# A change to a kernel

A Trainium2 kernel in raw Bass for eight cores. Each change is traced through the code before it is run; then its result is given, and at the end why.

## The inputs

From the reference program:

~~~python
kernel_name = 'mk_decoder_preln_d1_seqx_r8_8889a7'
~~~

The reference program's inputs, by name, type and shape, before any split over the cores:

~~~text
x: float32 [8, 256, 256]
ctx_2048: float32 [8, 1601, 256]
L0_attn_Wq: float32 [256, 2048]
L0_attn_Wk: float32 [256, 512]
L0_attn_Wv: float32 [256, 512]
L0_attn_Wo: float32 [2048, 256]
L0_xattn_q_w: float32 [256, 256]
L0_xattn_q_b: float32 [256]
L0_xattn_k_w: float32 [256, 256]
L0_xattn_k_b: float32 [256]
L0_xattn_v_w: float32 [256, 256]
L0_xattn_v_b: float32 [256]
L0_xattn_k_img_w: float32 [256, 256]
L0_xattn_k_img_b: float32 [256]
L0_xattn_v_img_w: float32 [256, 256]
L0_xattn_v_img_b: float32 [256]
L0_xattn_o_w: float32 [256, 256]
L0_xattn_o_b: float32 [256]
L0_xattn_norm_q_w: float32 [256]
L0_xattn_norm_k_w: float32 [256]
L0_xattn_norm_k_img_w: float32 [256]
L0_ffn_Wr: float32 [256, 8]
L0_ffn_Wg: float32 [8, 256, 256]
L0_ffn_Wu: float32 [8, 256, 256]
L0_ffn_Wd: float32 [8, 256, 256]
~~~

## The kernel

This version passes the check below. Parts that the changes do not touch are left out, as marked.

~~~python
import concourse.bass as bass
from concourse import mybir
from contextlib import ExitStack
F32 = mybir.dt.float32
BF16 = mybir.dt.bfloat16
F32R = mybir.dt.float32r
I32 = mybir.dt.int32
ALU = mybir.AluOpType
ACT = mybir.ActivationFunctionType
X_AXIS = mybir.AxisListType.X
P = 128
CORES, S, D = 8, 256, 256
NT = S // P
FT = D // P
LN_EPS, RMS_EPS = 1e-5, 1e-6
HQ, HKV, HD, WIN = 16, 4, 128, 64
NBLK = S // WIN
NSTEP = NBLK * 2
P_RING = 4
NH, XD = 16, 16
N_TXT, N_IMG = 1344, 257
NKEY = N_TXT + N_IMG
KT_TILES = -(-NKEY // P)
LAST = NKEY - (KT_TILES - 1) * P
MIX = N_TXT // P
HALF = N_TXT - MIX * P
NG = 4
GH = NH // NG
PHASES = [(g, qt) for qt in range(NT) for g in range(NG)]
NPH = len(PHASES)
NPAIR = NPH // 2
PSTEPS = -(-KT_TILES // 2)
XSTEP = NPH * PSTEPS
PARTS = [(0, 0), (1, 0), (2, 0), (0, 1), (1, 1), (0, 2), (1, 2)]
QSLOT = [(0, 3), (3, 5), (5, 7)]
NPART = len(PARTS)
KROWS = XD * NPART
XROWS = KROWS + 2
TOPROW = XD * (NPART - 1)
MAXN = N_TXT // 3
MAX_CHUNKS = [(0, MAXN), (MAXN, MAXN), (2 * MAXN, MAXN), (N_TXT, N_IMG)]
NCHK = len(MAX_CHUNKS)
NO_SCORE = -3e38
XP_RING = 3
KW_RING = 3
CHUNKS = [(0, 2), (2, 4), (4, 6), (6, 8), (8, 10), (10, 11), (11, 13)]
NCH = len(CHUNKS)
NORM_BATCHES = [(0, 6), (6, 13)]
VW = XD + 1
E, F = 8, 256
W_OWN = 4
W_RAW = 2
NEWTON = 3
def kinds_of(t):
    return [(0, 0, P)] if t < MIX else [(0, 0, HALF), (1, HALF, P)] if t == MIX else [(1, 0, key_count(t))]
def chunk_of(t):
    return next((j, t - t0) for j, (t0, t1) in enumerate(CHUNKS) if t0 <= t < t1)
def v_slots(t):
    return (t,) if t < MIX else (MIX, MIX + 1) if t == MIX else (t + 1,)
def key_count(t):
    return LAST if t == KT_TILES - 1 else P
def chunk_keys(j):
    return CHUNKS[j][0] * P, min(CHUNKS[j][1] * P, NKEY)
def key_kinds(j):
    k0, k1 = chunk_keys(j)
    return [(w, max(k0, a), min(k1, b)) for w, a, b in ((0, 0, N_TXT), (1, N_TXT, NKEY)) if max(k0, a) < min(k1, b)]
EARLY = 3
def maxima(ph):
    return [("mx", ph, h, c) for h in range(GH) for c in range(NCHK)]
def step_tiles(s):
    i = s % PSTEPS
    return range(2 * i, min(2 * i + 2, KT_TILES))
FRONT = [(("ak", 0), 0), (("ak", 1), 1), (("aq", 0), 1), (("aq", 1), 1), (("ak", 2), 1), (("ak", 3), 2), (("vt", 0), 1), (("vt", 1), 0),
         (("aq", 2), 1), (("aq", 3), 2), (("aq", 4), 1), (("kind",), 0), (("aq", 5), 1), (("aq", 6), 0), (("aq", 7), 0)]
class Context:
    def __init__(self):
        self.made, self.squared = 0, 0
        self.after = [(6, g) for g in ([("kr", 0)], [], [("sc", 0)], [("kt", 0), ("sc", 1), ("ks", 0)],
                                       [("kp", 0), ("kt", 1), ("sc", 2), ("ks", 1)], [("kp", 1), ("kt", 2), ("ks", 2)])]
        self.after += [(13, g) for g in ([("kr", 1), ("kp", 2)], [], [("sc", 3)], [("kt", 3), ("sc", 4)],
                                         [("ks", 3), ("kt", 4), ("sc", 5)], [("ks", 4), ("kt", 5), ("kp", 3), ("sc", 6)],
                                         [("ks", 5), ("kt", 6), ("kp", 4)], [("ks", 6), ("kp", 5)],
                                         [("kp", 6), ("krow",)] + [("kd", g) for g in range(NG)])]
    def product(self):
        t = self.made
        self.made += 1
        j, i = chunk_of(t)
        last = t + 1 == CHUNKS[j][1]
        return [("kv", t)] + self.squares(t) + ([("ct", j + 2)] if last and j + 2 < NCH else [])
    def squares(self, until):
        out = [("sq", t) for t in range(self.squared, until)]
        self.squared = until
        return out
    def next(self):
        if not self.after or self.after[0][0] > self.made:
            return []
        need, group = self.after.pop(0)
        return (self.squares(need) if self.squared < need else []) + group
def schedule():
    context = Context()
    ev = [("ln",), ("ct", 0)] + context.product() + [("xt",), ("ct", 1)]
    for e, keys in FRONT:
        for _ in range(keys):
            ev += context.product()
        ev += [e] + context.next()
    early = maxima(0)
    def some(n):
        return [early.pop(0) for _ in range(min(n, len(early)))]
    behind = {3: [("o", 0, 0), ("o", 0, 1)], 4: [("o", 0, 2), ("o", 0, 3), ("x1", 0)], 5: [("xa", 0), ("xT", 0)], 6: [("q", 0), ("qsq", 0)],
              7: [("qr", 0)]}
    for i in range(-2, NSTEP):
        ev += [("n", i)] if i >= 0 else []
        ev += [("s", i + 2)] if i + 2 < NSTEP else []
        ev += [("v", i - 1)] if i == 4 else []
        ev += [("e", i + 1)] if 0 <= i + 1 < NSTEP else []
        ev += [("t", i)] if i >= 0 else []
        ev += [("v", i - 1)] if i >= 1 and i != 4 else []
        ev += context.next() + behind.get(i, [])
    while context.after:
        ev += context.next()
    ev += [("v", NSTEP - 1), ("o", 1, 0), ("qx", 0, 0)] + some(4) + [("o", 1, 1)] + some(4) + [("qx", 0, 1), ("o", 1, 2)] + some(len(early))
    ev += [("mred", 0), ("o", 1, 3), ("mpost", 0)] + maxima(1)[:EARLY] + [("x1", 1), ("wd", 0), ("wd", 1), ("wrd",)]
    mid = {s: [] for s in range(XSTEP)}
    end = {s: [] for s in range(XSTEP + 1)}
    for ph in range(1, NPH):
        s0, s1 = max(0, PSTEPS * (ph - 1) - 2), PSTEPS * ph - 2
        units = maxima(ph)[EARLY if ph == 1 else 0:]
        for i, e in enumerate(units):
            at, part = divmod(i * (s1 - s0) * 3 // len(units), 3)
            (mid if part == 0 else end)[s0 + at].append(e)
        end[s1 - 1] += [("mred", ph)]
        end[s1] += [("mpost", ph)]
    for at, steps in ((1, [("qx", 0, 2)]), (2, [("xa", 1)]), (3, [("xT", 1), ("xb", 0)]), (4, [("q", 1), ("qsq", 1)]), (6, [("qx", 0, 3), ("xb", 1)]),
                      (8, [("qr", 1)])):
        end[at] += steps
    for g in range(NG):
        end[11 + 2 * g] += [("qx", 1, g)]
    for o in range(NPAIR - 1):
        mid[2 * PSTEPS * (o + 1) + 2] += [("otr", o)]
    for at, steps in ((31, [("atr", 0)]), (32, [("oproj", 0), ("ln3", 0)]), (36, [("ln3a", 0)]), (37, [("cT", 0)])):
        end[at] += steps
    for e, at in ((0, 9), (1, 18), (2, 26), (3, 34), (4, 43), (5, 48)):
        end[at] += [("ws", e), ("wd", e + W_RAW)]
    end[48] += [("wr",)]
    for s in range(XSTEP):
        ev += [("st", s)] + mid[s]
        if s:
            ev += [("pv", s - 1)]
        if s and s % (2 * PSTEPS) == 0:
            ev += [("oev", s // (2 * PSTEPS) - 1)]
        ev += end[s]
    ev += [("pv", XSTEP - 1), ("oev", NPAIR - 1), ("warm", 0, 3), ("otr", NPAIR - 1), ("warm", 0, 6), ("atr", 1), ("warm", 0, 2),
           ("oproj", 1), ("warm", 0, 18), ("ln3", 1), ("cT", 1), ("warm", 0, 3)]
    ev += [("gu", 0), ("router",), ("hi", 0), ("gates",)]
    for e in range(1, E - 1):
        ev += [("gu", e)] + ([("dn", e - 1)] if e < E - 2 else []) + [("hi", e)] + ([("ws", e + W_OWN + 1)] if e <= 2 else [])
    ev += [("gu", E - 1), ("dn", E - 3), ("hi", E - 1), ("dn", E - 2)] + [("dl", t) for t in range(NT)]
    return ev
SCHEDULE = schedule()
MISC1 = dict.fromkeys(("ct", "kv", "kt", "xT", "q", "qx", "mx"), (6, 7))
MISC3 = dict.fromkeys(("mx", "mpost", "xT", "q", "qx", "otr", "atr", "oproj", "cT"), (4, 5, 7))
BANKS = [MISC1 | dict.fromkeys(("xt", "ak", "aq", "vt", "v"), (4, 5)) | {"s": (0, 1), "t": (2, 3)},
         MISC1 | {"v": (4,), "o": (5,), "s": (0, 1), "t": (2, 3), "mx": (0, 1, 2, 3)},
         MISC3 | {"st": (0, 2), "gu": (0, 2), "router": (7,), "dn": (4, 5), "dl": (5, 0)}]
O_BANK = 6
def bank_uses():
    used, turn, place, stretch, before = [0] * 8, {}, {}, 0, None
# ... lines 168 to 172 left out
        banks = BANKS[stretch].get(e[0])
        if banks and e not in place:
# ... lines 175 to 180 left out
PLACE, USED_BEFORE = bank_uses()
def decoder_layer(nc, a, out):
    ctx = ExitStack()
    with ctx:
        def sb(name, shape, dt=F32, stack=ctx):
            return stack.enter_context(nc.sbuf_tensor(name, shape, dt))
        def sem(name):
            return ctx.enter_context(nc.semaphore(name))
        X = sb("X", [P, NT, D])
# ... lines 190 to 202 left out
        Vc = sb("Vc", [P, KT_TILES + 1, NH, VW])
        with ExitStack() as sk:
            ks01_made = sb("ks01_made", [P, 4 * NKEY], stack=sk)
            ks23_wq = sb("ks23_wq", [P, 4 * NKEY], stack=sk)
        w3p = []
        for i in range(2):
            w3p += [sb(f"w3p{W_OWN + 2 * i + k}", [P, 2, 3, FT, F], F32R) for k in range(2)]
            sb(f"w3p_rest{i}", [P, 4 * NKEY - 4 * 3 * FT * F])
        KS = [m[:, :].bitcast(BF16).rearrange("p (g h n) -> p g h n", g=2, h=4) for m in (ks01_made, ks23_wq)]
        QS = sb("QS", [P, NG, 4, S], BF16)
        xq_w = sb("xq_w", [P, FT, D])
        xq_b = sb("xq_b", [P, D])
        norm_q = sb("norm_q", [P, D])
        xn = sb("xn", [P, NT, D])
        qraw = sb("qraw", [P, NT, D])
        qres = xn
        qparts = sb("qparts", [P, NT, NH, XROWS], BF16)
        qpart = qparts[:, :, :, 0:KROWS].rearrange("p u h (i d) -> p u h i d", d=XD)
        sumsq_q = sb("sumsq_q", [P, NT])
        q_rstd = sb("q_rstd", [P, NT])
        xmax = sb("xmax", [P, NPH, GH, 2, NCHK - 1])
        junk = sb("junk", [P, D])
        with ExitStack() as sa:
            XT = sb("XT", [P, FT, S], stack=sa)
            xT = XT
            made = ks01_made
            at = [k * FT * 2 * D for k in range(6)]
# ... lines 230 to 233 left out
            XN = made[:, at[5]:at[5] + NT * D].rearrange("p (t n) -> p t n", t=NT)
# ... lines 235 to 239 left out
            VT = wv_vt[:, FT * HKV * HD:].rearrange("p (h n) -> p h n", h=HKV)
            kw = wv_vt[:, 0:KW_RING * FT * 2 * P].rearrange("p (r f n) -> p r f n", r=KW_RING, f=FT)
            wo = sb("wo", [P, HQ, D], stack=sa)
            QT = sb("QT", [P, NBLK, HQ, WIN], stack=sa)
            KT = sb("KT", [P, HKV, S], stack=sa)
            V = sb("V", [P, 3, HKV * HD], stack=sa)
            PA = sb("PA", [P, P_RING, 512], stack=sa)
            PT = sb("PT", [P, 2, 512], stack=sa)
            OT = sb("OT", [P, HQ, S], stack=sa)
# ... lines 249 to 259 left out
        with ExitStack() as sc:
# ... lines 261 to 266 left out
            PX = sb("PX", [P, XP_RING, 2, 512], stack=sc)
            Osb = sb("Osb", [P, 2, S], stack=sc)
            attn = sb("attn", [P, NT, D], stack=sc)
            oinv = sb("oinv", [P, 2, 2, 4], stack=sc)
            otmp = sb("otmp", [P, 2, 64], stack=sc)
            wr = sb("wr", [P, FT, E], stack=sc)
# ... lines 273 to 284 left out
        psum = ctx.enter_context(nc.psum_tensor("psum", [P, 8, 512], F32))
# ... lines 286 to 308 left out
        qsq_done, q_parts, q_copied = sem("qsq_done"), sem("q_parts"), sem("q_copied")
        mneg_ready = sem("mneg_ready")
        pv_done, o_evac, o_scaled = sem("pv_done"), sem("o_evac"), sem("o_scaled")
# ... lines 312 to 319 left out
        def wait_full(eng, *e):
            b, n = PLACE[e]
            eng.wait_ge(bank_full[b], n + 1)
        def wait_read(eng, *e):
            b, n = PLACE[e]
            eng.wait_ge(bank_free[b], n + 1)
        def wait_all_read(eng, steps):
            last = {}
            for e in steps:
                b, n = PLACE[e]
                last[b] = max(last.get(b, 0), n + 1)
            for b, n in sorted(last.items()):
                eng.wait_ge(bank_free[b], n)
        def link_on(eng, semaphore):
            count = [0]
            def link(ins):
                count[0] += 1
                ins.then_inc(semaphore, 1)
                eng.wait_ge(semaphore, count[0])
            return link
        @block.sync
        def _(sp):
            def load_heads(w, n, h0, h1, done):
                sp.dma_start(w[:, :, h0 * HD:h1 * HD],
                             a[n][:, h0 * HD:h1 * HD].rearrange("(f p) n -> p f n", p=P)).then_inc(done, 16)
            def wt(name):
                return a[name].rearrange("(f p) n -> p f n", p=P)
            c_ = a["ctx"]
            def load_text(t0, t1, done):
                sp.dma_start(ctxk[:, t0:t1, :], c_[N_IMG + t0 * P:N_IMG + t1 * P, :].rearrange("(t p) d -> p t d", p=P)).then_inc(done, 16)
            def load_kv(i, s):
                sp.dma_start(xkv_w[i][:, :, 0:D], wt(f"wT_k{s}")).then_inc(load_xkv[i], 16)
                sp.dma_start(xkv_w[i][:, :, D:2 * D], wt(f"wT_v{s}")).then_inc(load_xkv[i], 16)
            def load_kv_bias(i, s):
                sp.dma_start(xkv_b[i][:, 0:D], a[f"L0_xattn_k{s}_b"].partition_broadcast(P)).then_inc(load_kvb[i], 16)
                sp.dma_start(xkv_b[i][:, D:2 * D], a[f"L0_xattn_v{s}_b"].partition_broadcast(P)).then_inc(load_kvb[i], 16)
# ... lines 356 to 386 left out
            for e in SCHEDULE:
                kind_, arg = e[0], e[1:]
                if kind_ == "krow":
                    sp.wait_ge(kind_cast, 1)
                    wait_all_read(sp, [("kv", t) for t in range(KT_TILES)])
                    wait_all_read(sp, [("ak", k) for k in range(2)])
                    sp.wait_ge(k_split, NCH)
                    for half in range(2):
                        sp.dma_start(KS[half][KROWS:XROWS, :, :, :].rearrange("p g h n -> p (g h) n"),
                                     kind.unsqueeze(1).to_broadcast([2, NH // 2, NKEY])).then_inc(kind_rows, 16)
                elif kind_ == "kd":
                    g = arg[0]
                    half, r = divmod(g, 2)
                    for i, (pk, _) in enumerate(PARTS):
                        sp.dma_start(KS[half][XD * i:XD * (i + 1), r, :, :], kp[64 * r:64 * r + 64, pk, half, :]).then_inc(ks_loaded[g], 16)
                elif kind_ == "wrd":
                    sp.dma_start(wr[:, :, :], a["L0_ffn_Wr"].rearrange("(f p) n -> p f n", p=P)).then_inc(load_r, 16)
                    sp.dma_start(tri[:, :, :], a["c_tri"]).then_inc(load_r, 16)
                elif kind_ == "wd":
# ... lines 406 to 418 left out
        @block.tensor
        def _(pe):
            def product(dst, stationary, moving, first, last):
                for k, (s_, m_) in enumerate(((0, 0), (0, 1), (1, 0))):
                    mm = pe.matmul(dst, stationary(s_), moving(m_), start=first and k == 0, stop=last and k == 2)
                return mm
            def project(dst, w, head):
                for f in range(FT):
                    mm = pe.matmul(dst, w[:, f, head * HD:(head + 1) * HD], XT[:, f, :], start=(f == 0), stop=(f == FT - 1))
                return mm
            pe.wait_ge(load_ident, 16)
            OBv = bank[O_BANK].rearrange("p (k q) -> p k q", k=2)
            for e in SCHEDULE:
# ... lines 432 to 438 left out
                if kind_ == "warm":
                    b, n = arg
                    wait_read(pe, "st", XSTEP - 2)
                    for k in range(n):
                        pe.matmul(bank[b], identb[:, :], identb[:, :].unsqueeze(1).to_broadcast([P, 4, P]), start=True, stop=True)
# ... lines 444 to 449 left out
                elif kind_ == "ak":
                    k = arg[0]
                    if k == 0:
                        wait_read(pe, "xt")
                    pe.wait_ge(load_k if k < 2 else load_v, 16)
                    for u in range(2):
                        mm = project(dst[:, u * S:(u + 1) * S], wk if k < 2 else wv, 2 * (k % 2) + u)
# ... lines 457 to 514 left out
                elif kind_ == "ct":
                    j = arg[0]
                    pe.wait_ge(ctx_loaded[(0, 1, 2, 2, 2, 3, 3)[j]], 64 if j >= 5 else 16)
                    for f in range(FT):
                        for i, t in enumerate(range(*CHUNKS[j])):
# ... lines 520 to 550 left out
                elif kind_ == "q":
                    u = arg[0]
                    pe.wait_ge(load_xq, 48)
                    wait_read(pe, "xT", u)
                    for f in range(FT):
                        mm = pe.matmul(dst[:, 0:D], xT[:, f, u * P:(u + 1) * P], xq_w[:, f, :], start=(f == 0), stop=(f == FT - 1))
                    mm.then_inc(done, 1)
                elif kind_ == "qx":
                    u, g = arg
                    pe.wait_ge(q_copied, 3 * (u + 1))
                    for h in range(4):
                        mm = pe.matmul(dst[0:KROWS, h * P:(h + 1) * P], qparts[:, u, GH * g + h, 0:KROWS], identb[:, :], start=True, stop=True)
                    mm.then_inc(done, 1)
                elif kind_ == "mx":
                    ph, h, c = arg
                    g, qt = PHASES[ph]
                    if (h, c) == (0, 0):
                        pe.wait_ge(ks_loaded[g], 16 * NPART)
                        wait_read(pe, "qx", qt, g)
                    k0, kn = MAX_CHUNKS[c]
                    pe.matmul(dst[:, 0:kn], QS[0:KROWS, g, h, qt * P:(qt + 1) * P], KS[g // 2][0:KROWS, g % 2, h, k0:k0 + kn],
                              start=True, stop=True).then_inc(done, 1)
                elif kind_ == "mpost":
                    g, qt = PHASES[arg[0]]
                    pe.wait_ge(mneg_ready, arg[0] + 1)
                    for h in range(GH):
                        mm = pe.matmul(dst[TOPROW:XROWS, h * P:(h + 1) * P], qparts[:, qt, GH * g + h, TOPROW:XROWS], identb[:, :],
                                       start=True, stop=True, tile_position=(0, TOPROW))
                    mm.then_inc(done, 1)
                elif kind_ == "st":
                    s = arg[0]
                    g, qt = PHASES[s // PSTEPS]
                    if s < 2:
                        pe.wait_ge(bank_free[b + 1], USED_BEFORE[b + 1])
                    if s == 0:
                        pe.wait_ge(kind_rows, 32)
                    if s % PSTEPS == 0:
                        wait_read(pe, "mpost", s // PSTEPS)
                    for k, t in enumerate(step_tiles(s)):
                        kn = key_count(t)
                        for h in range(GH):
                            mm = pe.matmul(psum[0:kn, b + k, h * P:(h + 1) * P], KS[g // 2][0:XROWS, g % 2, h, t * P:t * P + kn],
                                           QS[0:XROWS, g, h, qt * P:(qt + 1) * P], start=True, stop=True)
                    mm.then_inc(done, 1)
                elif kind_ == "pv":
                    s = arg[0]
                    ph = s // PSTEPS
                    g = PHASES[ph][0]
                    if s == 0:
                        pe.wait_ge(bank_free[O_BANK], USED_BEFORE[O_BANK])
                        wait_all_read(pe, [("kv", k) for k in range(KT_TILES)])
                    if s and s % (2 * PSTEPS) == 0:
                        pe.wait_ge(o_evac, ph // 2)
                    wait_read(pe, "st", s)
                    for k, t in enumerate(step_tiles(s)):
                        kn = key_count(t)
                        for v in v_slots(t):
                            for h in range(GH):
                                mm = pe.matmul(OBv[32 * h:32 * h + VW, v // (MIX + 1), (g % 2) * P:(g % 2 + 1) * P], Vc[0:kn, v, GH * g + h, :],
                                               PX[0:kn, s % XP_RING, k, h * P:(h + 1) * P], start=(v == 0), stop=(v == KT_TILES),
                                               skip_group_check=True, tile_position=(0, 32 * h))
                    mm.then_inc(pv_done, 1)
                elif kind_ == "otr":
                    pe.wait_ge(o_evac, arg[0] + 1)
                    for kd in range(2):
                        for gg in range(2):
                            o = (2 * kd + gg) * P
                            mm = pe.transpose(dst[:, o:o + P], Osb[:, kd, gg * P:(gg + 1) * P], ident[:, :])
                    mm.then_inc(done, 1)
                elif kind_ == "atr":
                    u = arg[0]
                    wait_all_read(pe, [("otr", 2 * u), ("otr", 2 * u + 1)])
                    for f in range(FT):
                        mm = pe.transpose(dst[:, f * P:(f + 1) * P], attn[:, u, f * P:(f + 1) * P], ident[:, :])
                    mm.then_inc(done, 1)
                elif kind_ == "oproj":
                    u = arg[0]
                    pe.wait_ge(load_xo, 32)
                    wait_read(pe, "atr", u)
                    for f in range(FT):
                        mm = pe.matmul(dst[:, 0:D], attnT[:, f, u * P:(u + 1) * P], xo_w[:, f, :], start=(f == 0), stop=(f == FT - 1))
# ... lines 632 to 645 left out
                elif kind_ == "gu":
                    ex = arg[0]
                    if ex == 0:
                        wait_all_read(pe, [("cT", u) for u in range(NT)])
                    pe.wait_ge(w_lo, ex + 1)
                    for j in range(2):
# ... lines 652 to 672 left out
        def _(act):
# ... lines 674 to 676 left out
            for e in SCHEDULE:
# ... lines 678 to 705 left out
                elif kind_ == "t":
                    i = arg[0]
                    wait_full(act, *e)
                    if i >= 2:
                        wait_full(act, "v", i - 2)
                    act.activation(PT[:, i % 2, :], src, ACT.Copy).then_inc(done, 1)
                elif kind_ == "ct":
                    k0, k1 = chunk_keys(arg[0])
                    wait_full(act, *e)
                    act.activation(ctxT[:, arg[0] % 2, :, 0:k1 - k0], src_f[:, :, 0:k1 - k0], ACT.Copy).then_inc(done, 1)
                elif kind_ == "sq":
                    t = arg[0]
                    kn = key_count(t)
                    wait_read(act, "kv", t)
                    if t:
                        act.wait_ge(sq_done, t)
                    act.activation(junk[0:kn, :], ctxk[0:kn, t, :], ACT.Square, accum_out=sumsq[0:kn, t:t + 1]).then_inc(sq_done, 1)
                elif kind_ == "kt":
                    j = arg[0]
# ... lines 725 to 733 left out
                elif kind_ == "kp":
                    j = arg[0]
                    k0, k1 = chunk_keys(j)
                    wait_read(act, "kt", j)
                    act.activation(kp[:, 1, :, k0:k1], kw[:, j % KW_RING, :, 0:k1 - k0], ACT.Copy).then_inc(k_second, 1)
                elif kind_ == "xT":
                    u = arg[0]
                    wait_full(act, *e)
                    act.activation(xT[:, :, u * P:(u + 1) * P], src[:, 0:D].rearrange("p (f n) -> p f n", f=FT), ACT.Copy).then_inc(done, 1)
                elif kind_ == "qsq":
                    u = arg[0]
                    wait_read(act, "q", u)
                    if u == 0:
                        act.wait_ge(sq_done, KT_TILES)
                    else:
                        act.wait_ge(qsq_done, u)
                    act.activation(junk[:, :], qraw[:, u, :], ACT.Square, accum_out=sumsq_q[:, u:u + 1]).then_inc(qsq_done, 1)
                elif kind_ == "qr":
                    u = arg[0]
                    for i, (s0, s1) in enumerate(QSLOT):
                        act.wait_ge(q_parts, 3 * u + i + 1)
                        act.activation(qpart[:, u, :, s0 + 1:s1, :],
                                       qpart[:, u, :, s0:s0 + 1, :].to_broadcast([P, NH, s1 - s0 - 1, XD]), ACT.Copy).then_inc(q_copied, 1)
                elif kind_ == "qx":
                    u, g = arg
                    wait_full(act, *e)
                    act.activation(QS[0:KROWS, g, :, u * P:(u + 1) * P], src[0:KROWS, :].rearrange("p (h n) -> p h n", h=4),
                                   ACT.Copy).then_inc(done, 1)
                elif kind_ == "mpost":
                    g, qt = PHASES[arg[0]]
                    wait_full(act, *e)
                    act.activation(QS[TOPROW:XROWS, g, :, qt * P:(qt + 1) * P], src[TOPROW:XROWS, :].rearrange("p (h n) -> p h n", h=GH),
                                   ACT.Copy).then_inc(done, 1)
                elif kind_ == "st":
                    s = arg[0]
                    nt, kn = len(step_tiles(s)), key_count(step_tiles(s)[-1])
                    wait_full(act, *e)
                    if s >= XP_RING:
                        act.wait_ge(pv_done, s - XP_RING + 1)
                    act.activation(PX[0:kn, s % XP_RING, 0:nt, :], psum[0:kn, b:b + nt, :], ACT.Exp, scale=float(XD) ** -0.5).then_inc(done, 1)
                elif kind_ == "oev":
                    o = arg[0]
                    act.wait_ge(pv_done, 2 * PSTEPS * (o + 1))
                    if o:
                        wait_full(act, "otr", o - 1)
                    act.activation(Osb[:, :, :], bank[O_BANK].rearrange("p (k q) -> p k q", k=2), ACT.Copy).then_inc(o_evac, 1)
                elif kind_ == "atr":
                    wait_full(act, *e)
                    act.activation(attnT[:, :, arg[0] * P:(arg[0] + 1) * P], src[:, 0:D].rearrange("p (f n) -> p f n", f=FT), ACT.Copy).then_inc(done, 1)
                elif kind_ == "wr":
                    act.wait_ge(load_r, 32)
                    act.activation(wrp[:, 0, :, :], wr[:, :, :], ACT.Copy).then_inc(wr_split, 1)
                elif kind_ == "ws" and arg[0] >= W_OWN + 2:
                    ex = arg[0]
                    act.wait_ge(load_w[ex % W_RAW], 48 * (ex // W_RAW + 1))
                    wait_full(act, "st", XSTEP - 1)
                    act.activation(w3p[ex][:, 0, :, :, :], w3[:, ex % W_RAW, :, :, :], ACT.Copy).then_inc(w_late, 1)
                elif kind_ == "cT":
                    wait_full(act, *e)
                    act.activation(XT3[:, 0, :, arg[0] * P:(arg[0] + 1) * P], src[:, 0:D].rearrange("p (f n) -> p f n", f=FT), ACT.Copy).then_inc(c_xhi, 1)
                elif kind_ == "router":
                    act.wait_ge(c_shift, 1)
# ... lines 796 to 800 left out
                elif kind_ == "hi":
                    ex = arg[0]
                    wait_read(act, "gu", ex)
                    if ex >= 2:
                        wait_full(act, "dn", ex - 2)
                    act.activation(hT[:, ex % 2, 0, :, :], hf[:, ex % 2, :].rearrange("p (m n) -> p m n", m=FT), ACT.Copy).then_inc(c_hhi, 1)
        @block.vector
        def _(dve):
            link = link_on(dve, chain)
            def inverse_root(src, scale, eps, n, result):
# ... lines 811 to 815 left out
                for k in range(NEWTON):
# ... lines 817 to 824 left out
                    link(dve.scalar_tensor_tensor(out=result if k == NEWTON - 1 else y, in0=t, scalar=1.5, in1=y,
                                                  op0=ALU.add, op1=ALU.mult))
            def layer_norm(tiles, dst):
                t0, t1 = tiles[0], tiles[-1] + 1
                for t in tiles:
                    ins = dve.bn_stats(stats[:, t, :], X[:, t, :])
                link(ins)
                for t in tiles:
                    ins = dve.bn_aggr(meanvar[:, t, :], stats[:, t, :])
                link(ins)
                inverse_root(meanvar[:, t0:t1, 1], 1.0, LN_EPS, len(tiles), rstd[:, t0:t1])
                for t in tiles:
                    ins = dve.tensor_scalar(dst[:, t, :], X[:, t, :], meanvar[:, t, 0:1], rstd[:, t:t + 1], ALU.subtract, ALU.mult)
                return ins
# ... lines 839 to 841 left out
            for e in SCHEDULE:
# ... lines 843 to 925 left out
                elif kind_ == "q":
                    u = arg[0]
                    wait_full(dve, *e)
                    dve.tensor_tensor(qraw[:, u, :], src[:, 0:D], xq_b[:, :], ALU.add).then_inc(done, 1)
                elif kind_ == "qr":
                    u = arg[0]
# ... lines 932 to 937 left out
                    link(dve.scalar_tensor_tensor(out=qraw[:, u, :], in0=qraw[:, u, :], scalar=q_rstd[:, u:u + 1], in1=norm_q[:, :],
                                                  op0=ALU.mult, op1=ALU.mult))
                    dve.tensor_copy(part[0], raw).then_inc(q_parts, 1)
                    dve.wait_ge(q_parts, 3 * u + 1)
                    link(dve.tensor_tensor(res, raw, part[0], ALU.subtract))
                    dve.tensor_copy(part[1], res).then_inc(q_parts, 1)
                    dve.wait_ge(q_parts, 3 * u + 2)
                    dve.tensor_tensor(part[2], res, part[1], ALU.subtract).then_inc(q_parts, 1)
                elif kind_ == "mx":
                    ph, h, c = arg
                    w, i = divmod(c, NCHK - 1)
                    wait_full(dve, *e)
                    dve.tensor_reduce(xmax[:, ph, h, w, i:i + 1], src[:, 0:MAX_CHUNKS[c][1]], X_AXIS, ALU.max).then_inc(done, 1)
                elif kind_ == "mred":
                    ph = arg[0]
                    g, qt = PHASES[ph]
                    wait_all_read(dve, maxima(ph))
                    dve.tensor_reduce(qparts[:, qt, GH * g:GH * (g + 1), KROWS:XROWS], xmax[:, ph, :, :, :], X_AXIS, ALU.max,
                                      negate=True).then_inc(mneg_ready, 1)
                elif kind_ == "otr":
                    qt, half = divmod(arg[0], 2)
                    wait_full(dve, *e)
                    ov = src.rearrange("p (k g h d) -> p k g h d", k=2, g=2, h=4)
                    link(dve.reciprocal(oinv[:, :, :, :], ov[:, :, :, :, XD]))
                    scaled = [otmp.rearrange("p g (h d) -> p g h d", h=4), ov[:, 1, :, :, 0:XD]]
                    for kd in range(2):
                        ins = dve.tensor_tensor(scaled[kd], ov[:, kd, :, :, 0:XD], oinv[:, kd, :, :].unsqueeze(3).to_broadcast([P, 2, 4, XD]), ALU.mult)
                    ins.then_inc(o_scaled, 1)
                    dve.wait_ge(o_scaled, arg[0] + 1)
                    dve.tensor_tensor(attn[:, qt, P * half:P * (half + 1)].rearrange("p (g h d) -> p g h d", g=2, h=4), scaled[1], scaled[0],
                                      ALU.add).then_inc(done, 1)
                elif kind_ == "oproj":
                    u = arg[0]
                    wait_full(dve, *e)
                    dve.wait_ge(x_biased, u + 1)
                    dve.tensor_tensor(X[:, u, :], X[:, u, :], src[:, 0:D], ALU.add).then_inc(done, 1)
                elif kind_ == "ln3":
                    u = arg[0]
                    wait_read(dve, "oproj", u)
                    if u:
                        layer_norm([u], XN3).then_inc(c_xn, 1)
# ... lines 979 to 990 left out
                elif kind_ == "router":
                    wait_full(dve, *e)
                    lv = src[:, 0:NT * E].rearrange("p (t e) -> p t e", e=E)
                    link(dve.tensor_reduce(top[:, :], lv, X_AXIS, ALU.max))
                    dve.tensor_tensor(logit[:, :, :], lv, top[:, :].unsqueeze(2).to_broadcast([P, NT, E]), ALU.subtract).then_inc(c_shift, 1)
                elif kind_ == "gates":
                    dve.wait_ge(c_exp, 1)
# ... lines 998 to 1037 left out
        def _(pool):
            link = link_on(pool, pool_chain)
            def inverse_root(src, scale, eps, y):
                n = y.shape[1]
                v, t = (k[:, 0:n] for k in pool_newton)
                link(pool.tensor_scalar(v, src, scale, eps, ALU.mult, ALU.add))
                link(pool.tensor_tensor(y, v, minus_half[:, 0:n], ALU.pow))
                link(pool.tensor_tensor(t, y, y, ALU.mult))
                link(pool.tensor_tensor(t, t, v, ALU.mult))
                link(pool.tensor_scalar(t, t, -0.5, 1.5, ALU.mult, ALU.add))
                return pool.tensor_tensor(y, y, t, ALU.mult)
            link(pool.memset(minus_half[:, :], -0.5))
            pool.memset(Vc[:, :, :, :], 1.0).then_inc(v_init, 1)
            pool.wait_ge(v_init, 1)
            pool.memset(Vc[HALF:P, MIX, :, :], 0.0).then_inc(v_init, 1)
            pool.wait_ge(v_init, 2)
            pool.memset(Vc[0:HALF, MIX + 1, :, :], 0.0).then_inc(v_init, 1)
            pool.wait_ge(load_ident, 16)
            pool.wait_ge(load_mask, 16)
# ... lines 1057 to 1060 left out
            for e in SCHEDULE:
# ... lines 1062 to 1079 left out
                elif kind_ == "xb":
                    u = arg[0]
                    pool.wait_ge(b_xn, u + 1)
                    pool.wait_ge(load_xo, 32)
                    pool.tensor_tensor(X[:, u, :], X[:, u, :], xo_b[:, :], ALU.add).then_inc(x_biased, 1)
                elif kind_ == "ln3" and arg[0] == 0:
                    pool.wait_ge(c_stats, 1)
                    inverse_root(meanvar[:, 0, 1:2], 1.0, LN_EPS, rstd[:, 0:1]).then_inc(c_root, 1)
                elif kind_ == "wr":
                    pool.wait_ge(wr_split, 1)
                    pool.tensor_tensor(wrp[:, 1, :, :], wr[:, :, :], wrp[:, 0, :, :].bitcast(F32), ALU.subtract).then_inc(wr_split, 1)
                elif kind_ == "ws":
                    ex = arg[0]
                    if ex < W_OWN + 2:
                        pool.wait_ge(load_w[ex % W_RAW], 48 * (ex // W_RAW + 1))
                        if ex >= W_OWN:
                            wait_full(pool, "st", XSTEP - 2 * PSTEPS - 1)
                        pool.tensor_copy(w3p[ex][:, 0, :, :, :], w3[:, ex % W_RAW, :, :, :]).then_inc(w_hi, 1)
                        pool.wait_ge(w_hi, ex + 1)
                    else:
                        pool.wait_ge(w_late, ex - W_OWN - 1)
                    for j in range(3):
                        for f in (range(FT) if ex >= W_OWN + 2 else [slice(0, FT)]):
# ... lines 1103 to 1105 left out
def kernel(**inputs):
# ... lines 1107 to 1109 left out
    def constants():
        r = _np.arange(P)[:, None] % WIN
        k = _np.arange(P)[None, :]
        own = (k < WIN) & (k <= r)
        std = (k >= r + 1) & (k <= r + WIN)
        swap = ((k < WIN) & (k <= r)) | ((k >= WIN) & (k - WIN >= r + 1))
        mask = _np.stack([_np.where(m, 0.0, -1e30) for m in (own, std, swap)], 1).astype(_np.float32)
        tri = _np.broadcast_to(_np.tril(_np.ones((E, E), _np.float32), -1), (P, E, E))
        kinds = _np.zeros((2, NKEY), _np.float32)
        kinds[0, :N_TXT] = 1.0
        kinds[1, N_TXT:] = 1.0
        return {"c_ident": _np.eye(P, dtype=_np.float32), "c_mask": mask, "c_tri": _np.ascontiguousarray(tri), "c_kind": kinds}
# ... lines 1122 to 1135 left out
    aps = {n[3:]: nc.dram_tensor(n, v.shape, mybir.dt.from_np(v.dtype), kind="ExternalInput").ap() for n, v in in_maps[0].items()}
    out = nc.dram_tensor("out_x", (S, D), F32, kind="ExternalOutput").ap()
# ... lines 1138 to 1141 left out
~~~

## The check

Each version is built for the chip and then run in the instruction-level simulator with its race detector on. The run must end, and the outputs must be finite and agree with the reference within bounds. A version can fail by a data race, a semaphore race, a deadlock, NaN or inf, wrong values, a read of memory that it has not written, or a refusal by the build. The simulator fills memory that was never written with NaN and refuses most reads of bytes that still belong to an earlier tile. The race detector takes semaphore waits and drains, with what follows from them, as order. Queue order serves between TensorE's matmuls and transposes, except in the row-tile case below; on another engine it does not order a compute instruction's write after an earlier compute instruction's read, whatever the distance. It also counts as data races, when nothing orders them, two engines on one PSUM bank and 32-partition quadrant, reads included; two matmuls from different row tiles of one tiling mode into one bank and quadrant; and two Pool instructions in which different Q7 cores both read or both write the same 16 partitions, the cores being counted from each operand's start partition. A wait on an engine's compute instruction covers its earlier compute instructions. Most reads of SBUF or PSUM bytes last written under another tensor's name are refused, padding included.

## Change 1, to the kernel above

~~~diff
--- before.py
+++ after.py
@@ -26,11 +26,15 @@
 HALF = N_TXT - MIX * P
 NG = 4
 GH = NH // NG
-PHASES = [(g, qt) for qt in range(NT) for g in range(NG)]
-NPH = len(PHASES)
-NPAIR = NPH // 2
-PSTEPS = -(-KT_TILES // 2)
-XSTEP = NPH * PSTEPS
+STAGES = [(0, (0,)), (1, (0,)), (2, (0, 1)), (3, (0, 1)), (0, (1,)), (1, (1,))]
+SUMS = [(0, 1), (2,), (3,), (4, 5)]
+NSUM = len(SUMS)
+TOPS = [(g, qt) for g, qts in STAGES for qt in qts]
+STEPS = [(i, range(t, min(t + (2 if len(qts) == 1 else 1), KT_TILES)))
+         for i, (g, qts) in enumerate(STAGES) for t in range(0, KT_TILES, 2 if len(qts) == 1 else 1)]
+XSTEP = len(STEPS)
+FIRST = [next(s for s, (i, _) in enumerate(STEPS) if i == k) for k in range(len(STAGES))]
+FIRST_SUM = [FIRST[stages[0]] for stages in SUMS] + [XSTEP]
 PARTS = [(0, 0), (1, 0), (2, 0), (0, 1), (1, 1), (0, 2), (1, 2)]
 QSLOT = [(0, 3), (3, 5), (5, 7)]
 NPART = len(PARTS)
@@ -67,9 +71,6 @@
 EARLY = 3
 def maxima(ph):
     return [("mx", ph, h, c) for h in range(GH) for c in range(NCHK)]
-def step_tiles(s):
-    i = s % PSTEPS
-    return range(2 * i, min(2 * i + 2, KT_TILES))
 FRONT = [(("ak", 0), 0), (("ak", 1), 1), (("aq", 0), 1), (("aq", 1), 1), (("ak", 2), 1), (("ak", 3), 2), (("vt", 0), 1), (("vt", 1), 0),
          (("aq", 2), 1), (("aq", 3), 2), (("aq", 4), 1), (("kind",), 0), (("aq", 5), 1), (("aq", 6), 0), (("aq", 7), 0)]
 class Context:
@@ -106,8 +107,9 @@
     early = maxima(0)
     def some(n):
         return [early.pop(0) for _ in range(min(n, len(early)))]
+    parts = [("qc", 0, i) for i in range(len(QSLOT))]
     behind = {3: [("o", 0, 0), ("o", 0, 1)], 4: [("o", 0, 2), ("o", 0, 3), ("x1", 0)], 5: [("xa", 0), ("xT", 0)], 6: [("q", 0), ("qsq", 0)],
-              7: [("qr", 0)]}
+              7: [("qr", 0)] + parts}
     for i in range(-2, NSTEP):
         ev += [("n", i)] if i >= 0 else []
         ev += [("s", i + 2)] if i + 2 < NSTEP else []
@@ -119,37 +121,35 @@
     while context.after:
         ev += context.next()
     ev += [("v", NSTEP - 1), ("o", 1, 0), ("qx", 0, 0)] + some(4) + [("o", 1, 1)] + some(4) + [("qx", 0, 1), ("o", 1, 2)] + some(len(early))
-    ev += [("mred", 0), ("o", 1, 3), ("mpost", 0)] + maxima(1)[:EARLY] + [("x1", 1), ("wd", 0), ("wd", 1), ("wrd",)]
+    ev += [("mred", 0), ("o", 1, 3), ("mpost", 0), ("x1", 1)] + maxima(1)[:EARLY] + [("wd", 0), ("wd", 1), ("wrd",)]
     mid = {s: [] for s in range(XSTEP)}
     end = {s: [] for s in range(XSTEP + 1)}
-    for ph in range(1, NPH):
-        s0, s1 = max(0, PSTEPS * (ph - 1) - 2), PSTEPS * ph - 2
-        units = maxima(ph)[EARLY if ph == 1 else 0:]
+    for tops, s0, s1 in (((1, 2, 3), 0, FIRST[2] - 2), ((4, 5), FIRST[2] - 2, FIRST[3] - 2), ((6, 7), FIRST[3] - 2, FIRST[5] - 2)):
+        units = [e for m in tops for e in maxima(m) + [("mred", m)]][EARLY if 1 in tops else 0:]
         for i, e in enumerate(units):
             at, part = divmod(i * (s1 - s0) * 3 // len(units), 3)
             (mid if part == 0 else end)[s0 + at].append(e)
-        end[s1 - 1] += [("mred", ph)]
-        end[s1] += [("mpost", ph)]
-    for at, steps in ((1, [("qx", 0, 2)]), (2, [("xa", 1)]), (3, [("xT", 1), ("xb", 0)]), (4, [("q", 1), ("qsq", 1)]), (6, [("qx", 0, 3), ("xb", 1)]),
-                      (8, [("qr", 1)])):
+            if e[0] == "mred":
+                end[s0 + at + 1] += [("mpost", e[1])]
+    for at, steps in ((0, [("qx", 0, 2)]), (1, [("xa", 1), ("xT", 1)]), (2, [("q", 1), ("xb", 0)]), (3, [("qsq", 1), ("xb", 1)]), (5, [("qr", 1)]),
+                      (6, [("qc", 1, 0)]), (7, [("qc", 1, 1), ("qc", 1, 2), ("qx", 1, 2)]), (9, [("qx", 0, 3)]), (12, [("qx", 1, 3)]),
+                      (20, [("qx", 1, 0)]), (22, [("qx", 1, 1)])):
         end[at] += steps
-    for g in range(NG):
-        end[11 + 2 * g] += [("qx", 1, g)]
-    for o in range(NPAIR - 1):
-        mid[2 * PSTEPS * (o + 1) + 2] += [("otr", o)]
-    for at, steps in ((31, [("atr", 0)]), (32, [("oproj", 0), ("ln3", 0)]), (36, [("ln3a", 0)]), (37, [("cT", 0)])):
+    for o in range(NSUM - 1):
+        mid[FIRST_SUM[o + 1] + 2] += [("otr", o)]
+    for at, steps in ((43, [("atr", 0)]), (44, [("oproj", 0), ("ln3", 0)]), (48, [("ln3a", 0)]), (50, [("cT", 0)])):
         end[at] += steps
-    for e, at in ((0, 9), (1, 18), (2, 26), (3, 34), (4, 43), (5, 48)):
+    for e, at in ((0, 14), (1, 19), (2, 24), (3, 29), (4, 40), (5, 49)):
         end[at] += [("ws", e), ("wd", e + W_RAW)]
-    end[48] += [("wr",)]
+    end[33] += [("wr",)]
     for s in range(XSTEP):
         ev += [("st", s)] + mid[s]
         if s:
             ev += [("pv", s - 1)]
-        if s and s % (2 * PSTEPS) == 0:
-            ev += [("oev", s // (2 * PSTEPS) - 1)]
+        if s in FIRST_SUM[1:]:
+            ev += [("oev", FIRST_SUM.index(s) - 1)]
         ev += end[s]
-    ev += [("pv", XSTEP - 1), ("oev", NPAIR - 1), ("warm", 0, 3), ("otr", NPAIR - 1), ("warm", 0, 6), ("atr", 1), ("warm", 0, 2),
+    ev += [("pv", XSTEP - 1), ("oev", NSUM - 1), ("warm", 0, 3), ("otr", NSUM - 1), ("warm", 0, 6), ("atr", 1), ("warm", 0, 2),
            ("oproj", 1), ("warm", 0, 18), ("ln3", 1), ("cT", 1), ("warm", 0, 3)]
     ev += [("gu", 0), ("router",), ("hi", 0), ("gates",)]
     for e in range(1, E - 1):
@@ -206,7 +206,7 @@
             ks23_wq = sb("ks23_wq", [P, 4 * NKEY], stack=sk)
         w3p = []
         for i in range(2):
-            w3p += [sb(f"w3p{W_OWN + 2 * i + k}", [P, 2, 3, FT, F], F32R) for k in range(2)]
+            w3p = [sb(f"w3p{W_OWN + 2 - 2 * i + k}", [P, 2, 3, FT, F], F32R) for k in range(2)] + w3p
             sb(f"w3p_rest{i}", [P, 4 * NKEY - 4 * 3 * FT * F])
         KS = [m[:, :].bitcast(BF16).rearrange("p (g h n) -> p g h n", g=2, h=4) for m in (ks01_made, ks23_wq)]
         QS = sb("QS", [P, NG, 4, S], BF16)
@@ -220,7 +220,7 @@
         qpart = qparts[:, :, :, 0:KROWS].rearrange("p u h (i d) -> p u h i d", d=XD)
         sumsq_q = sb("sumsq_q", [P, NT])
         q_rstd = sb("q_rstd", [P, NT])
-        xmax = sb("xmax", [P, NPH, GH, 2, NCHK - 1])
+        xmax = sb("xmax", [P, len(TOPS), GH, 2, NCHK - 1])
         junk = sb("junk", [P, D])
         with ExitStack() as sa:
             XT = sb("XT", [P, FT, S], stack=sa)
@@ -422,6 +422,9 @@
                 for k, (s_, m_) in enumerate(((0, 0), (0, 1), (1, 0))):
                     mm = pe.matmul(dst, stationary(s_), moving(m_), start=first and k == 0, stop=last and k == 2)
                 return mm
+            def step_columns(banks, nq, tile, head):
+                b, c = (tile, head) if nq == 1 else divmod(head, 2)
+                return banks[:, b, c * nq * P:(c + 1) * nq * P]
             def project(dst, w, head):
                 for f in range(FT):
                     mm = pe.matmul(dst, w[:, f, head * HD:(head + 1) * HD], XT[:, f, :], start=(f == 0), stop=(f == FT - 1))
@@ -563,7 +566,7 @@
                     mm.then_inc(done, 1)
                 elif kind_ == "mx":
                     ph, h, c = arg
-                    g, qt = PHASES[ph]
+                    g, qt = TOPS[ph]
                     if (h, c) == (0, 0):
                         pe.wait_ge(ks_loaded[g], 16 * NPART)
                         wait_read(pe, "qx", qt, g)
@@ -571,7 +574,7 @@
                     pe.matmul(dst[:, 0:kn], QS[0:KROWS, g, h, qt * P:(qt + 1) * P], KS[g // 2][0:KROWS, g % 2, h, k0:k0 + kn],
                               start=True, stop=True).then_inc(done, 1)
                 elif kind_ == "mpost":
-                    g, qt = PHASES[arg[0]]
+                    g, qt = TOPS[arg[0]]
                     pe.wait_ge(mneg_ready, arg[0] + 1)
                     for h in range(GH):
                         mm = pe.matmul(dst[TOPROW:XROWS, h * P:(h + 1) * P], qparts[:, qt, GH * g + h, TOPROW:XROWS], identb[:, :],
@@ -579,35 +582,37 @@
                     mm.then_inc(done, 1)
                 elif kind_ == "st":
                     s = arg[0]
-                    g, qt = PHASES[s // PSTEPS]
+                    i, tiles = STEPS[s]
+                    g, qts = STAGES[i]
                     if s < 2:
                         pe.wait_ge(bank_free[b + 1], USED_BEFORE[b + 1])
                     if s == 0:
                         pe.wait_ge(kind_rows, 32)
-                    if s % PSTEPS == 0:
-                        wait_read(pe, "mpost", s // PSTEPS)
-                    for k, t in enumerate(step_tiles(s)):
+                    if s in FIRST:
+                        wait_all_read(pe, [("mpost", TOPS.index((g, qt))) for qt in qts])
+                    for k, t in enumerate(tiles):
                         kn = key_count(t)
                         for h in range(GH):
-                            mm = pe.matmul(psum[0:kn, b + k, h * P:(h + 1) * P], KS[g // 2][0:XROWS, g % 2, h, t * P:t * P + kn],
-                                           QS[0:XROWS, g, h, qt * P:(qt + 1) * P], start=True, stop=True)
+                            mm = pe.matmul(step_columns(psum[0:kn, b:b + 2, :], len(qts), k, h), KS[g // 2][0:XROWS, g % 2, h, t * P:t * P + kn],
+                                           QS[0:XROWS, g, h, qts[0] * P:(qts[-1] + 1) * P], start=True, stop=True)
                     mm.then_inc(done, 1)
                 elif kind_ == "pv":
                     s = arg[0]
-                    ph = s // PSTEPS
-                    g = PHASES[ph][0]
+                    i, tiles = STEPS[s]
+                    g, qts = STAGES[i]
                     if s == 0:
                         pe.wait_ge(bank_free[O_BANK], USED_BEFORE[O_BANK])
                         wait_all_read(pe, [("kv", k) for k in range(KT_TILES)])
-                    if s and s % (2 * PSTEPS) == 0:
-                        pe.wait_ge(o_evac, ph // 2)
+                    if s and s in FIRST_SUM:
+                        pe.wait_ge(o_evac, FIRST_SUM.index(s))
                     wait_read(pe, "st", s)
-                    for k, t in enumerate(step_tiles(s)):
+                    q0 = g % 2 * P if len(qts) == 1 else 0
+                    for k, t in enumerate(tiles):
                         kn = key_count(t)
                         for v in v_slots(t):
                             for h in range(GH):
-                                mm = pe.matmul(OBv[32 * h:32 * h + VW, v // (MIX + 1), (g % 2) * P:(g % 2 + 1) * P], Vc[0:kn, v, GH * g + h, :],
-                                               PX[0:kn, s % XP_RING, k, h * P:(h + 1) * P], start=(v == 0), stop=(v == KT_TILES),
+                                mm = pe.matmul(OBv[32 * h:32 * h + VW, v // (MIX + 1), q0:q0 + len(qts) * P], Vc[0:kn, v, GH * g + h, :],
+                                               step_columns(PX[0:kn, s % XP_RING, :, :], len(qts), k, h), start=(v == 0), stop=(v == KT_TILES),
                                                skip_group_check=True, tile_position=(0, 32 * h))
                     mm.then_inc(pv_done, 1)
                 elif kind_ == "otr":
@@ -619,7 +624,7 @@
                     mm.then_inc(done, 1)
                 elif kind_ == "atr":
                     u = arg[0]
-                    wait_all_read(pe, [("otr", 2 * u), ("otr", 2 * u + 1)])
+                    wait_all_read(pe, [("otr", o) for o in range(NSUM) if any(u in STAGES[i][1] for i in SUMS[o])])
                     for f in range(FT):
                         mm = pe.transpose(dst[:, f * P:(f + 1) * P], attn[:, u, f * P:(f + 1) * P], ident[:, :])
                     mm.then_inc(done, 1)
@@ -748,32 +753,33 @@
                     else:
                         act.wait_ge(qsq_done, u)
                     act.activation(junk[:, :], qraw[:, u, :], ACT.Square, accum_out=sumsq_q[:, u:u + 1]).then_inc(qsq_done, 1)
-                elif kind_ == "qr":
-                    u = arg[0]
-                    for i, (s0, s1) in enumerate(QSLOT):
-                        act.wait_ge(q_parts, 3 * u + i + 1)
-                        act.activation(qpart[:, u, :, s0 + 1:s1, :],
-                                       qpart[:, u, :, s0:s0 + 1, :].to_broadcast([P, NH, s1 - s0 - 1, XD]), ACT.Copy).then_inc(q_copied, 1)
+                elif kind_ == "qc":
+                    u, i = arg
+                    s0, s1 = QSLOT[i]
+                    act.wait_ge(q_parts, 3 * u + i + 1)
+                    act.activation(qpart[:, u, :, s0 + 1:s1, :],
+                                   qpart[:, u, :, s0:s0 + 1, :].to_broadcast([P, NH, s1 - s0 - 1, XD]), ACT.Copy).then_inc(q_copied, 1)
                 elif kind_ == "qx":
                     u, g = arg
                     wait_full(act, *e)
                     act.activation(QS[0:KROWS, g, :, u * P:(u + 1) * P], src[0:KROWS, :].rearrange("p (h n) -> p h n", h=4),
                                    ACT.Copy).then_inc(done, 1)
                 elif kind_ == "mpost":
-                    g, qt = PHASES[arg[0]]
+                    g, qt = TOPS[arg[0]]
                     wait_full(act, *e)
                     act.activation(QS[TOPROW:XROWS, g, :, qt * P:(qt + 1) * P], src[TOPROW:XROWS, :].rearrange("p (h n) -> p h n", h=GH),
                                    ACT.Copy).then_inc(done, 1)
                 elif kind_ == "st":
                     s = arg[0]
-                    nt, kn = len(step_tiles(s)), key_count(step_tiles(s)[-1])
+                    i, tiles = STEPS[s]
+                    nt, kn = max(len(tiles), len(STAGES[i][1])), key_count(tiles[-1])
                     wait_full(act, *e)
                     if s >= XP_RING:
                         act.wait_ge(pv_done, s - XP_RING + 1)
                     act.activation(PX[0:kn, s % XP_RING, 0:nt, :], psum[0:kn, b:b + nt, :], ACT.Exp, scale=float(XD) ** -0.5).then_inc(done, 1)
                 elif kind_ == "oev":
                     o = arg[0]
-                    act.wait_ge(pv_done, 2 * PSTEPS * (o + 1))
+                    act.wait_ge(pv_done, FIRST_SUM[o + 1])
                     if o:
                         wait_full(act, "otr", o - 1)
                     act.activation(Osb[:, :, :], bank[O_BANK].rearrange("p (k q) -> p k q", k=2), ACT.Copy).then_inc(o_evac, 1)
@@ -950,12 +956,12 @@
                     dve.tensor_reduce(xmax[:, ph, h, w, i:i + 1], src[:, 0:MAX_CHUNKS[c][1]], X_AXIS, ALU.max).then_inc(done, 1)
                 elif kind_ == "mred":
                     ph = arg[0]
-                    g, qt = PHASES[ph]
+                    g, qt = TOPS[ph]
                     wait_all_read(dve, maxima(ph))
                     dve.tensor_reduce(qparts[:, qt, GH * g:GH * (g + 1), KROWS:XROWS], xmax[:, ph, :, :, :], X_AXIS, ALU.max,
                                       negate=True).then_inc(mneg_ready, 1)
                 elif kind_ == "otr":
-                    qt, half = divmod(arg[0], 2)
+                    g, qts = STAGES[SUMS[arg[0]][0]]
                     wait_full(dve, *e)
                     ov = src.rearrange("p (k g h d) -> p k g h d", k=2, g=2, h=4)
                     link(dve.reciprocal(oinv[:, :, :, :], ov[:, :, :, :, XD]))
@@ -964,8 +970,11 @@
                         ins = dve.tensor_tensor(scaled[kd], ov[:, kd, :, :, 0:XD], oinv[:, kd, :, :].unsqueeze(3).to_broadcast([P, 2, 4, XD]), ALU.mult)
                     ins.then_inc(o_scaled, 1)
                     dve.wait_ge(o_scaled, arg[0] + 1)
-                    dve.tensor_tensor(attn[:, qt, P * half:P * (half + 1)].rearrange("p (g h d) -> p g h d", g=2, h=4), scaled[1], scaled[0],
-                                      ALU.add).then_inc(done, 1)
+                    if len(qts) == 1:
+                        heads = attn[:, qts[0], 0:P].rearrange("p (g h d) -> p g h d", g=2, h=4)
+                    else:
+                        heads = attn[:, :, GH * XD * g:GH * XD * (g + 1)].rearrange("p u (h d) -> p u h d", h=4)
+                    dve.tensor_tensor(heads, scaled[1], scaled[0], ALU.add).then_inc(done, 1)
                 elif kind_ == "oproj":
                     u = arg[0]
                     wait_full(dve, *e)
@@ -1093,7 +1102,7 @@
                     if ex < W_OWN + 2:
                         pool.wait_ge(load_w[ex % W_RAW], 48 * (ex // W_RAW + 1))
                         if ex >= W_OWN:
-                            wait_full(pool, "st", XSTEP - 2 * PSTEPS - 1)
+                            wait_full(pool, "st", FIRST_SUM[NSUM - 1] - 1)
                         pool.tensor_copy(w3p[ex][:, 0, :, :, :], w3[:, ex % W_RAW, :, :, :]).then_inc(w_hi, 1)
                         pool.wait_ge(w_hi, ex + 1)
                     else:
~~~

### Trace

1. The diff, hunk by hunk.
- Constants: `PHASES`, `NPAIR` and `PSTEPS` give way to `STAGES`, `SUMS`, `TOPS`, `STEPS`, `FIRST` and `FIRST_SUM`.
- `step_tiles` goes. `qr` on ACT is split into `qc` events, and `("x1", 1)` moves before the early maxima.
- The schedule of `mx`, `mred`, `mpost`, `qx`, `qc`, `otr`, `atr`, `ws` and `wr` is redistributed over `mid` and `end`.
- `w3p` 4, 5 and 6, 7 trade the two KS regions. `xmax` is sized by `len(TOPS)`.
- PE: `step_columns`, 256-column `st` and `pv` matmuls in stages of two query tiles, and new waits for `mpost`, `o_evac` and `atr`.
- ACT: `qc`, the `nt` of `st`, and the `oev` count. DVE: the `attn` slice of `otr`. Pool: the `st` wait of `ws`.

2. Numbers. NKEY = 1601, so KT_TILES = 13, LAST = 65, MIX = 10. A stage with one query tile has 7 steps, one with two has 13. XSTEP = 7+7+13+13+7+7 = 54. FIRST = [0, 7, 14, 27, 40, 47] and FIRST_SUM = [0, 14, 27, 40, 54]. TOPS = (0,0), (1,0), (2,0), (2,1), (3,0), (3,1), (0,1), (1,1).

3. Score columns. With `nq` = 1, tile k and head h give bank b+k, columns 128h. With `nq` = 2, head 3 gives `divmod(3, 2)` = (1, 1): bank b+1, columns 256:512. Each matmul stays inside one bank, as the Trainium skill's PSUM page requires. ACT reads `nt = max(len(tiles), len(STAGES[i][1]))`: 2 for a two-query step; for step 6 (tile 12 alone) it is 1 with kn = 65. All those columns are written, and `pv` reads the same layout in PX. This closes.

4. Is accumulation in bank 6 intact? `start=(v == 0)` clears the bits over bank × quadrant. For sum 0, group 1 starts at step 7: group 0's data stays, its sums being complete, and group 1's v = 11 finds clear bits and overwrites columns 128:256. In sum 1, q0 = 0 with 256 columns, and v = 11 goes to k = 1 on cleared bits. The sums come out complete.

5. Evacuation. `pv` 14, 27 and 40 wait for `o_evac` 1, 2 and 3; `oev` waits for `pv_done` 14, 27, 40 and 54 and is emitted after `pv` 13, 26, 39 and 53. `otr` o sits in `mid` 16, 29 and 42, and `oev` o waits for `otr` o-1 to be full. There is no cycle here. `atr` 0 waits for `otr` 0, 1, 2, and `atr` 1 for 1, 2, 3. The two-query write `attn[:, :, 64g:64(g+1)]` takes u from the transposed `gg`, which matches 256 columns of (query tile, query).

6. Do the w3p regions stay safe? `[4, 5]` now lie in ks23 and `[6, 7]` in ks01. The list after both passes is [4, 5, 6, 7]. Pool's `ws` 4 waits for `st` 39 full, after the last reader of KS[1] (stage 3 ends at step 39). ACT's `ws` 6 waits for `st` 53. The pairs take 6144 of 6404 floats, as before. Closed by `wait_full(pool, "st", FIRST_SUM[NSUM - 1] - 1)`.

7. Bank parity. XSTEP falls from 56 to 54, still even, so `warm` on bank 0 after `st` 52 follows that bank's last score read, on the alternation (0, 2). The body of `bank_uses` is partly left out; nothing rests on more than its event-order numbering, which `wait_read` with `n + 1` presupposes.

8. Maxima placement, first span: tops (1, 2, 3), s0 = 0, s1 = FIRST[2] - 2 = 12. Each top gives 16 `mx` + 1 `mred` = 17, so 51 units; `[EARLY if 1 in tops else 0:]` drops 3, leaving 48. Unit i goes to `divmod(i * 36 // 48, 3)`.
- `mred` 1: i = 13, 9 → (3, 0), `mid[3]`; `mpost` 1 in `end[4]`, ahead of `st` 7.
- First `mx` of top 2, (2,0): i = 14, 10 → (3, 1), `end[3]`; its `("qx", 0, 2)` is in `end[0]`, earlier.
- `mred` 2: i = 30, 22 → (7, 1), `end[7]`; `mpost` 2 in `end[8]`.
- First `mx` of top 3, (2,1): i = 31, 1116 // 48 = 23 → (7, 2), so `end[7]`.
- Next `mx` of top 3: i = 32, 24 → (8, 0), `mid[8]`.
- `mred` 3: i = 47, 35 → (11, 2), `end[11]`; `mpost` 3 in `end[12]`, ahead of `st` 14.

9. Where is `("qx", 1, 2)`? In `(7, [("qc", 1, 1), ("qc", 1, 2), ("qx", 1, 2)])`, appended by `end[at] += steps` after the unit loop has filled `end[7]`. So `end[7]` holds, in order, ..., `("mred", 2)`, `("mx", 3, 0, 0)`, `("qc", 1, 1)`, `("qc", 1, 2)`, `("qx", 1, 2)`. The first maximum of top 3 precedes the query transpose it needs.

10. What does PE do at `("mx", 3, 0, 0)`? `g, qt = TOPS[ph]` is (2, 1), and since (h, c) = (0, 0) it runs `wait_read(pe, "qx", qt, g)`, that is `("qx", 1, 2)`. The wait is `eng.wait_ge(bank_free[b], n + 1)` with the place of that `qx`. Its increment comes from ACT's copy, which does `wait_full(act, *e)` on `bank_full`, raised by PE's own `qx` matmuls. Those come later in PE's program. Can another read supply the count? Uses of that bank before it number only n, each freed once, so n + 1 is not reached. PE stops there.

11. Could `ev` be reordered? Every engine walks `for e in SCHEDULE` in list order, and `ev += end[s]` copies the list unchanged. A second engine cannot issue PE's `qx`. The blockage is on every schedule.

12. Remaining spans. Tops 4, 5: s0 = 12, s1 = 25, 34 units; top 4 starts in `mid[12]` after `qx` (0,3) at `end[9]`, top 5 at i = 17, 17*39//34 = 19 → step 18, after `qx` (1,3) at `end[12]`. Tops 6, 7 start at `mid[25]` and later, after `qx` (1,0) and (1,1) at 20 and 22. These are in order. `qc` 1 at `end[6]` and `end[7]` follows `qr` 1 at `end[5]`, with `q_parts` counts 4, 5, 6.

13. Weighing. The column layout, the sums, the evacuation and the region swap all close. The one fault found is the order inside `end[7]`: PE waits at `("mx", 3, 0, 0)` for a read of `("qx", 1, 2)`, which PE itself issues only afterwards. No printed access before that point shows a race. The forecast is a hang: PE stuck in the tail of step 7, ACT and DVE stuck behind it.

Verdict before the run: it deadlocks (chance of passing: 4 in 100).

### Result

The version deadlocked.

~~~text
DeadlockException: Deadlock detected!
simulate(): machine quiescent with 21 timeline(s) still parked — deadlock:
  core 0 I-153: parked on SemWait { wait: SyncWait { sync_type: semaphore, id: 179, ant_name: Some("w_lo"), wait_mode: sem_ge_imm, wait_value: Some(5), wait_reg: None }, receive_overhead_ns: 0 }
  core 0 I-2400: parked on SemWait { wait: SyncWait { sync_type: semaphore, id: 107, ant_name: Some("bank_full7"), wait_mode: sem_ge_imm, wait_value: Some(28), wait_reg: None }, receive_overhead_ns: 8 }
  core 0 I-2997: parked on SemWait { wait: SyncWait { sync_type: semaphore, id: 105, ant_name: Some("bank_full5"), wait_mode: sem_ge_imm, wait_value: Some(24), wait_reg: None }, receive_overhead_ns: 7 }
[cut]
~~~

## Trying a fix

Steps 9 and 10 found this. The printed waits fit: `bank_full7` at 28 and `bank_full5` at 24 likely belong to ACT's `("qx", 1, 2)` and DVE's `("mx", 3, 0, 0)`, and `w_lo` at 5 needs Pool's `ws` 4, which waits for `st` 39. The transpose must precede that maximum.

~~~diff
--- before.py
+++ after.py
@@ -133,5 +133,5 @@
                 end[s0 + at + 1] += [("mpost", e[1])]
     for at, steps in ((0, [("qx", 0, 2)]), (1, [("xa", 1), ("xT", 1)]), (2, [("q", 1), ("xb", 0)]), (3, [("qsq", 1), ("xb", 1)]), (5, [("qr", 1)]),
-                      (6, [("qc", 1, 0)]), (7, [("qc", 1, 1), ("qc", 1, 2), ("qx", 1, 2)]), (9, [("qx", 0, 3)]), (12, [("qx", 1, 3)]),
+                      (6, [("qc", 1, 0), ("qc", 1, 1), ("qc", 1, 2), ("qx", 1, 2)]), (9, [("qx", 0, 3)]), (12, [("qx", 1, 3)]),
                       (20, [("qx", 1, 0)]), (22, [("qx", 1, 1)])):
         end[at] += steps
~~~

All of `end[6]` precedes `end[7]`, so PE issues `("qx", 1, 2)` before `("mx", 3, 0, 0)`. The three `qc` copies still follow `("qr", 1)` in `end[5]` and keep their order, so `q_copied` reaches 6. The bank turns of the moved events shift, but `PLACE` is recomputed from the schedule. What remains is a fault in a left-out line, or a race that the deadlock hid; the other `qx` events already come before their maxima. Chance of passing: 88 in 100.

The patched version passed the check.

The run confirms that the moved transpose ends the deadlock and that no race, second hang or wrong value lay behind it; the patched version was not run on a chip. The patch cures the fault. It gives up the spread of the `qc` copies over steps 6 and 7. By the same arithmetic `mid[7]` could take the last three events too, since top 3 starts in `end[7]`; that placement was not run. The readings of `w_lo` and of the two bank counts rest on left-out lines, and PE's own wait is not among the printed messages.

## Why change 1 failed

The deciding rule comes from the code: each engine walks `SCHEDULE` in order, so a wait cannot be met by the same engine's later instruction. Before the change, top 6 was (2, 1): its maxima began at step 33, and `("qx", 1, 2)` stood in `end[15]`. A chip would hang too (not run); the Trainium skill's page on hangs names unsatisfiable semaphore waits as a cause.

The trace in hindsight. The forecast was right, and steps 8 to 10 decided it. Step 7 rested on the partly omitted `bank_uses`, and the finding does not need it beyond the event's place. The first result confirms the hang, but it does not test steps 3 to 6 beyond the early steps. The patched version, which keeps those hunks and passed, supports them in the simulator.

To carry over. When schedule events are placed by arithmetic and others appended to the same slot, compute the slot and the order inside it for the first consumer of each producer, such as the first `mx` of each top against its `qx`.
